# Weight loads split and interleaved with the lookup-table loads, with the pad memset and the dense-weight sum moved on the Vector queue

A Trainium2 kernel in raw Bass, reviewed for correctness before it was run.

## The reference

~~~python
import numpy as np
import jax
import jax.numpy as jnp
def _softmax(x, axis=-1):
    return jax.nn.softmax(x, axis=axis)
def _gelu(x):
    return jax.nn.gelu(x, approximate=True)
def _silu(x):
    return jax.nn.silu(x)
def _sigmoid(x):
    return jax.nn.sigmoid(x)
def _layernorm(x, axis=-1, eps=1e-05):
    m = jnp.mean(x, axis=axis, keepdims=True)
    v = jnp.var(x, axis=axis, keepdims=True)
    return (x - m) / jnp.sqrt(v + eps)
def _scatter_add(tgt, idx, src, axis=0):
    return tgt.at[idx].add(src)
def _segment_sum(src, seg, n):
    return jax.ops.segment_sum(src, seg, n)
kernel_name = 'mk_dlrm_tower_d1_rec_r8_d6fb11'
def setup_inputs(seed: int=0):
    np.random.seed(seed)
    _w = jnp.asarray
    def _rec_inputs():
        import jax
        import jax.numpy as jnp
        _tk = jax.random.key(seed)
        ids = jnp.stack([jax.random.randint(jax.random.fold_in(_tk, 200 + f), (512,), 0, v, jnp.int32) for f, v in enumerate([12500, 12500, 1250, 1000, 1000, 125000, 1250, 1000, 1000, 12500, 12500, 1000, 12500, 12500, 12500, 12500, 1250, 12500, 1250, 1000, 1000, 1000, 1000, 1000, 1000, 1000])], axis=1)
        tbl_0 = 0.05 * jax.random.normal(jax.random.fold_in(_tk, 500 + 0), (12500, 128), jnp.float32)
        tbl_1 = 0.05 * jax.random.normal(jax.random.fold_in(_tk, 500 + 1), (12500, 128), jnp.float32)
        tbl_2 = 0.05 * jax.random.normal(jax.random.fold_in(_tk, 500 + 2), (1250, 128), jnp.float32)
        tbl_3 = 0.05 * jax.random.normal(jax.random.fold_in(_tk, 500 + 3), (1000, 128), jnp.float32)
        tbl_4 = 0.05 * jax.random.normal(jax.random.fold_in(_tk, 500 + 4), (1000, 128), jnp.float32)
        tbl_5 = 0.05 * jax.random.normal(jax.random.fold_in(_tk, 500 + 5), (125000, 128), jnp.float32)
        tbl_6 = 0.05 * jax.random.normal(jax.random.fold_in(_tk, 500 + 6), (1250, 128), jnp.float32)
        tbl_7 = 0.05 * jax.random.normal(jax.random.fold_in(_tk, 500 + 7), (1000, 128), jnp.float32)
        tbl_8 = 0.05 * jax.random.normal(jax.random.fold_in(_tk, 500 + 8), (1000, 128), jnp.float32)
        tbl_9 = 0.05 * jax.random.normal(jax.random.fold_in(_tk, 500 + 9), (12500, 128), jnp.float32)
        tbl_10 = 0.05 * jax.random.normal(jax.random.fold_in(_tk, 500 + 10), (12500, 128), jnp.float32)
        tbl_11 = 0.05 * jax.random.normal(jax.random.fold_in(_tk, 500 + 11), (1000, 128), jnp.float32)
        tbl_12 = 0.05 * jax.random.normal(jax.random.fold_in(_tk, 500 + 12), (12500, 128), jnp.float32)
        tbl_13 = 0.05 * jax.random.normal(jax.random.fold_in(_tk, 500 + 13), (12500, 128), jnp.float32)
        tbl_14 = 0.05 * jax.random.normal(jax.random.fold_in(_tk, 500 + 14), (12500, 128), jnp.float32)
        tbl_15 = 0.05 * jax.random.normal(jax.random.fold_in(_tk, 500 + 15), (12500, 128), jnp.float32)
        tbl_16 = 0.05 * jax.random.normal(jax.random.fold_in(_tk, 500 + 16), (1250, 128), jnp.float32)
        tbl_17 = 0.05 * jax.random.normal(jax.random.fold_in(_tk, 500 + 17), (12500, 128), jnp.float32)
        tbl_18 = 0.05 * jax.random.normal(jax.random.fold_in(_tk, 500 + 18), (1250, 128), jnp.float32)
        tbl_19 = 0.05 * jax.random.normal(jax.random.fold_in(_tk, 500 + 19), (1000, 128), jnp.float32)
        tbl_20 = 0.05 * jax.random.normal(jax.random.fold_in(_tk, 500 + 20), (1000, 128), jnp.float32)
        tbl_21 = 0.05 * jax.random.normal(jax.random.fold_in(_tk, 500 + 21), (1000, 128), jnp.float32)
        tbl_22 = 0.05 * jax.random.normal(jax.random.fold_in(_tk, 500 + 22), (1000, 128), jnp.float32)
        tbl_23 = 0.05 * jax.random.normal(jax.random.fold_in(_tk, 500 + 23), (1000, 128), jnp.float32)
        tbl_24 = 0.05 * jax.random.normal(jax.random.fold_in(_tk, 500 + 24), (1000, 128), jnp.float32)
        tbl_25 = 0.05 * jax.random.normal(jax.random.fold_in(_tk, 500 + 25), (1000, 128), jnp.float32)
        _rk = jax.random.fold_in(_tk, 7)
        r_dense_features = -0.000520686 + 1.00062 * jax.random.normal(jax.random.fold_in(_rk, 101), (512, 128), jnp.float32)
        W_top1 = 0.0405887 * jax.random.normal(jax.random.fold_in(_tk, 801), (607, 512), jnp.float32)
        W_top2 = 0.0441942 * jax.random.normal(jax.random.fold_in(_tk, 802), (512, 256), jnp.float32)
        W_top3 = 0.0625 * jax.random.normal(jax.random.fold_in(_tk, 803), (256, 1), jnp.float32)
        b_top1 = jnp.zeros((512,), jnp.float32)
        b_top2 = jnp.zeros((256,), jnp.float32)
        return (r_dense_features, ids, tbl_0, tbl_1, tbl_2, tbl_3, tbl_4, tbl_5, tbl_6, tbl_7, tbl_8, tbl_9, tbl_10, tbl_11, tbl_12, tbl_13, tbl_14, tbl_15, tbl_16, tbl_17, tbl_18, tbl_19, tbl_20, tbl_21, tbl_22, tbl_23, tbl_24, tbl_25, W_top1, b_top1, W_top2, b_top2, W_top3)
    r_dense_features, ids, tbl_0, tbl_1, tbl_2, tbl_3, tbl_4, tbl_5, tbl_6, tbl_7, tbl_8, tbl_9, tbl_10, tbl_11, tbl_12, tbl_13, tbl_14, tbl_15, tbl_16, tbl_17, tbl_18, tbl_19, tbl_20, tbl_21, tbl_22, tbl_23, tbl_24, tbl_25, W_top1, b_top1, W_top2, b_top2, W_top3 = _rec_inputs()
    def _L0_rec_setup():
        import jax, jax.numpy as jnp
        import numpy as np
        B, F, D = (2048, 26, 128)
        key = jax.random.key(seed)
        k1, k2 = jax.random.split(key)
        dense_features = jax.random.normal(k1, (B, D), dtype=jnp.float32)
        sparse_values = jax.random.normal(k2, (B, F, D), dtype=jnp.float32)
        return {'dense_features': dense_features, 'sparse_values': sparse_values}
    _L0_rec_all = _L0_rec_setup()
    _L0_rec_in = {k: v for k, v in _L0_rec_all.items() if k in ()}
    del _L0_rec_all
    return {'r_dense_features': r_dense_features, 'ids': ids, 'tbl_0': tbl_0, 'tbl_1': tbl_1, 'tbl_2': tbl_2, 'tbl_3': tbl_3, 'tbl_4': tbl_4, 'tbl_5': tbl_5, 'tbl_6': tbl_6, 'tbl_7': tbl_7, 'tbl_8': tbl_8, 'tbl_9': tbl_9, 'tbl_10': tbl_10, 'tbl_11': tbl_11, 'tbl_12': tbl_12, 'tbl_13': tbl_13, 'tbl_14': tbl_14, 'tbl_15': tbl_15, 'tbl_16': tbl_16, 'tbl_17': tbl_17, 'tbl_18': tbl_18, 'tbl_19': tbl_19, 'tbl_20': tbl_20, 'tbl_21': tbl_21, 'tbl_22': tbl_22, 'tbl_23': tbl_23, 'tbl_24': tbl_24, 'tbl_25': tbl_25, 'W_top1': W_top1, 'b_top1': b_top1, 'W_top2': W_top2, 'b_top2': b_top2, 'W_top3': W_top3}
def reference(r_dense_features, ids, tbl_0, tbl_1, tbl_2, tbl_3, tbl_4, tbl_5, tbl_6, tbl_7, tbl_8, tbl_9, tbl_10, tbl_11, tbl_12, tbl_13, tbl_14, tbl_15, tbl_16, tbl_17, tbl_18, tbl_19, tbl_20, tbl_21, tbl_22, tbl_23, tbl_24, tbl_25, W_top1, b_top1, W_top2, b_top2, W_top3):
    import jax
    import jax.numpy as jnp
    def _L0_rec_ref(dense_features, sparse_values):
        import jax, jax.numpy as jnp
        import numpy as np
        B, F, D = (2048, 26, 128)
        sd = jnp.einsum('bfd,bd->bf', sparse_values, dense_features)
        ss = jnp.einsum('bfd,bgd->bfg', sparse_values, sparse_values)
        iu, ju = jnp.triu_indices(F, k=1)
        pairs = ss[:, iu, ju]
        return jnp.concatenate([dense_features, sd, pairs], axis=1)
    e = jnp.stack([tbl_0[ids[:, 0]], tbl_1[ids[:, 1]], tbl_2[ids[:, 2]], tbl_3[ids[:, 3]], tbl_4[ids[:, 4]], tbl_5[ids[:, 5]], tbl_6[ids[:, 6]], tbl_7[ids[:, 7]], tbl_8[ids[:, 8]], tbl_9[ids[:, 9]], tbl_10[ids[:, 10]], tbl_11[ids[:, 11]], tbl_12[ids[:, 12]], tbl_13[ids[:, 13]], tbl_14[ids[:, 14]], tbl_15[ids[:, 15]], tbl_16[ids[:, 16]], tbl_17[ids[:, 17]], tbl_18[ids[:, 18]], tbl_19[ids[:, 19]], tbl_20[ids[:, 20]], tbl_21[ids[:, 21]], tbl_22[ids[:, 22]], tbl_23[ids[:, 23]], tbl_24[ids[:, 24]], tbl_25[ids[:, 25]]], axis=1)
    z = _L0_rec_ref(r_dense_features, e)
    z = z.reshape(z.shape[0], -1)
    h = jnp.concatenate([z, r_dense_features], axis=1)
    h = jnp.maximum(h @ W_top1 + b_top1, 0.0)
    h = jnp.maximum(h @ W_top2 + b_top2, 0.0)
    y = h @ W_top3
    return y
_drawn_inputs = setup_inputs
def setup_inputs(seed=0):
    import zlib
    import numpy as np
    out = dict(_drawn_inputs(seed))
    spreads = {'b_top1': (0.0, 0.1), 'b_top2': (0.0, 0.1)}
    factors = {}
    for name, (base, spread) in spreads.items():
        noise = np.random.default_rng([zlib.crc32(name.encode()), seed]).standard_normal(out[name].shape)
        drawn = base * np.exp(spread * noise) if base else spread * noise
        out[name] = jnp.asarray(drawn.astype(out[name].dtype))
    for name, factor in factors.items():
        out[name] = (out[name] * factor).astype(out[name].dtype)
    return out
~~~

## The kernel before

This version passed the check below.

~~~python
import concourse.bass as bass
from concourse import mybir
from contextlib import ExitStack
P = 128
B = 512
D = 128
F = 26
H1, H2 = 512, 256
CHUNKS = B // P
LOOKUP = [3, 4, 7, 8, 11, 19, 20, 21]
LROWS = 1000
KL = 8
RP = LROWS // KL
GATHER = [f for f in range(F) if f not in LOOKUP]
SLOT_FIELDS = GATHER + LOOKUP
NG, NL = len(GATHER), len(LOOKUP)
DENSE = F
SLOTS = 32
GROUPS = -(-NG // 4)
GROUP_AT = [NG - NG * (GROUPS - g) // GROUPS for g in range(GROUPS + 1)]
GROUP_OF = [g for g in range(GROUPS) for _ in range(GROUP_AT[g], GROUP_AT[g + 1])]
NJ = F
QS = 32
MM = 4
PARTS = QS // MM
FOLDW = 40
FOLD = 12
ZROWS = 14
NPAIR = F * (F - 1) // 2
NZ = F + NPAIR
KEPT = 2
WARM = 14
KZ = NZ // 3
ROWBUFS = 3
HOT = 12
KV = 6
def interaction_rows():
    pair_row, n = {}, D + F
    for i in range(F):
        for j in range(i + 1, F):
            pair_row[i, j] = n
            n += 1
    rows = []
    for r in range(ZROWS):
        for c in range(F):
            j = F - r
            if r == 0:
                rows.append(D + SLOT_FIELDS[c])
            elif c < j:
                a, b = SLOT_FIELDS[c], SLOT_FIELDS[j]
                rows.append(pair_row[min(a, b), max(a, b)])
            elif r <= FOLD:
                a, b = SLOT_FIELDS[c - j], SLOT_FIELDS[r]
                rows.append(pair_row[min(a, b), max(a, b)])
    return rows
def schedule():
    cost = {"lookup": 3.5, "gram": 0.8, "pairs": 0.3, "dense1": 0.9, "layer1": 2.6, "layer2": 1.7, "layer3": 0.4}
    turns = [("turn", c, g) for c in range(CHUNKS) for g in range(GROUPS)]
    order, clock, done = [], 7.0, 0
    def ready(n):
        return 5.0 + 1.04 * (n // GROUPS * NG + GROUP_AT[n % GROUPS + 1])
    main = [("lookup", q) for q in range(NL)] + [("dense",)]
    for c in range(CHUNKS):
        main += [("gram", c, h) for h in range(PARTS)] + [("flip", c)]
        main += [("layer2", c - 1)] * (c > 0) + [("dense1", c), ("pairs", c)] + [("layer3", c - 1)] * (c > 0)
        main += [("layer1", c)]
    main += [("layer2", c), ("layer3", c)]
    for s in main:
        needed = (s[1] + 1) * GROUPS if s[0] == "gram" and s[2] == 0 else 0
        kept = {"gram": KEPT, "flip": KEPT, "layer2": KEPT, "dense1": KEPT, "pairs": KEPT - 1}.get(s[0], 0)
        here = 0
        while done < len(turns) and (done < needed or (done + kept < len(turns) and ready(done + kept) <= clock
                                                       and here < 2)):
            clock = max(clock, ready(done)) + 0.4
            order.append(turns[done])
            done += 1
            here += 1
        order.append(s)
        clock += cost.get(s[0], 0)
    return order
ORDER = schedule()
RING = {}
RBANKS = GBANKS = 3
for _s in ORDER:
    if _s[0] in ("dense", "turn", "pairs", "layer2", "layer3"):
        RING[_s] = len(RING)
def build(nc, ids_gather, ids_lookup, row_ids, identity, dense, tables, w_pairs, w_dense, w2, w3, b1, b2, out):
    f32, f32r, i32 = mybir.dt.float32, mybir.dt.float32r, mybir.dt.int32
    ALU = mybir.AluOpType
    ACT = mybir.ActivationFunctionType
    with ExitStack() as ctx:
        def sb(name, shape, dt=f32):
            return ctx.enter_context(nc.sbuf_tensor(name, shape, dt))
        def pb(name, shape):
            return ctx.enter_context(nc.psum_tensor(name, shape, f32))
        def sem(name):
            return ctx.enter_context(nc.semaphore(name))
        featT = sb("featT", [P, B, SLOTS])
        rows = sb("rows", [P, ROWBUFS, NG, D])
        idx = sb("idx", [P, CHUNKS, NG], i32)
        want = sb("want", [P, NL, B], i32)
        rowid = sb("rowid", [P, KL])
        ident = sb("ident", [P, P])
        dense_rows = sb("dense_rows", [P, CHUNKS, D])
        denseT = sb("denseT", [P, CHUNKS, 4, QS])
        table = sb("table", [P, 2, KL, D])
        high = sb("high", [P, 2, KL, D], f32r)
        low = sb("low", [P, 2, KL, D], f32r)
        hot = sb("hot", [P, HOT, B], f32r)
        apart = sb("apart", [P, KL - KV, B])
        wp = sb("wp", [P, 3, H1])
        wd = sb("wd", [P, 2, H1])
        wds = sb("wds", [P, H1])
        w2s = sb("w2s", [P, H1 // P, H2])
        w3s = sb("w3s", [P, H2 // P])
        b1s = sb("b1s", [P, H1 // P])
        b2s = sb("b2s", [P, H2 // P])
        gram_rows = sb("gram_rows", [P, 2, QS, NJ])
        flipped = sb("flipped", [P, NJ, FOLDW])
        inter = sb("inter", [P, 2, ZROWS, F])
        interT = sb("interT", [P, 2, 3, P])
        hid1 = sb("hid1", [P, 2, H1 // P, P])
        hid2 = sb("hid2", [P, 2, H2 // P, P])
        y = sb("y", [1, B])
        idle = sb("idle", [P, B], mybir.dt.bfloat16)
        ring = [pb(f"ring{i}", [P, 512]) for i in range(RBANKS)]
        gram = [pb(f"gram{i}", [P, MM, P]) for i in range(GBANKS)]
        wide = [pb(f"wide{i}", [P, 512]) for i in range(2)]
        idx_loaded = sem("idx_loaded")
        want_loaded = [sem(f"want_loaded{q}") for q in range(NL)]
        rowid_loaded = sem("rowid_loaded")
        ident_loaded = sem("ident_loaded")
        dense_loaded = sem("dense_loaded")
        table_loaded = [sem(f"table_loaded{q}") for q in range(NL)]
        wp_loaded = sem("wp_loaded")
        wd_loaded = sem("wd_loaded")
        w2_loaded = sem("w2_loaded")
        small_loaded = sem("small_loaded")
        gathered = [[sem(f"gathered{c}_{g}") for g in range(GROUPS)] for c in range(CHUNKS)]
        idle_zero = sem("idle_zero")
        pads_zero = sem("pads_zero")
        wds_ready = sem("wds_ready")
        hot_dve = sem("hot_dve")
        hot_act = sem("hot_act")
        apart_done = sem("apart_done")
        high_ready = sem("high_ready")
        low_ready = sem("low_ready")
        hot_used = sem("hot_used")
        looked_up = sem("looked_up")
        ring_full = sem("ring_full")
        ring_dve = sem("ring_dve")
        ring_act = sem("ring_act")
        gram_full = sem("gram_full")
        gram_dve = sem("gram_dve")
        gram_act = sem("gram_act")
        flip_done = sem("flip_done")
        fold_done = sem("fold_done")
        inter_ready = sem("inter_ready")
        wide0_full = sem("wide0_full")
        wide1_full = sem("wide1_full")
        hid1_act = sem("hid1_act")
        hid1_dve = sem("hid1_dve")
        stored = sem("stored")
        block = ctx.enter_context(nc.Block())
        last_chunk_entry = {c: RING[("turn", c, GROUPS - 1)] for c in range(CHUNKS)}
        def wait_ring_out(eng, n):
            eng.wait_ge(ring_act if n % 2 else ring_dve, n // 2 + 1)
        def halves(q):
            return q + 2
        def steps_of(q):
            return [slice(0, KL // 2), slice(KL // 2, KL)] if q == 0 else [slice(0, KL)]
        @block.sync
        def _(sp):
            sp.dma_start(idx[:], ids_gather).then_inc(idx_loaded, 16)
            def load_table(q):
                if q >= 2:
                    sp.wait_ge(high_ready, halves(q - 2))
                    sp.wait_ge(low_ready, halves(q - 2))
                src = tables[SLOT_FIELDS[NG + q]].rearrange("(p k) d -> p k d", k=KL)
                sp.dma_start(table[0:112, q % 2], src[0:112]).then_inc(table_loaded[q], 16)
                sp.dma_start(table[112:RP, q % 2], src[112:RP]).then_inc(table_loaded[q], 16)
                sp.dma_start(want[:, q, :], ids_lookup[:, q, :]).then_inc(want_loaded[q], 16)
            load_table(0)
            sp.dma_start(rowid[:], row_ids).then_inc(rowid_loaded, 16)
            load_table(1)
            sp.dma_start(ident[:], identity).then_inc(ident_loaded, 16)
            sp.dma_start(dense_rows[:], dense.rearrange("(c p) d -> p c d", p=P)).then_inc(dense_loaded, 16)
            for q in range(2, NL):
                load_table(q)
            sp.dma_start(wp[0:KZ], w_pairs).then_inc(wp_loaded, 16)
            sp.dma_start(wd[:], w_dense).then_inc(wd_loaded, 16)
            sp.dma_start(w2s[:], w2.rearrange("(k p) n -> p k n", p=P)).then_inc(w2_loaded, 16)
            sp.dma_start(w3s[:], w3).then_inc(small_loaded, 16)
            sp.dma_start(b1s[:], b1).then_inc(small_loaded, 16)
            sp.dma_start(b2s[:], b2).then_inc(small_loaded, 16)
            wait_ring_out(sp, RING[("layer3", CHUNKS - 1)])
            wait_ring_out(sp, RING[("layer3", CHUNKS - 2)])
            sp.dma_start(out, y[:]).then_inc(stored, 16)
            sp.wait_ge(stored, 16)
        @block.gpsimd
        def _(pool):
            pool.wait_ge(idx_loaded, 16)
            for c in range(CHUNKS):
                for f in range(NG):
                    if c >= ROWBUFS and f in GROUP_AT:
                        pool.wait_ge(ring_full, RING[("turn", c - ROWBUFS, GROUP_OF[f])] + 1)
                    pool.indirect_dma_start(
                        rows[:, c % ROWBUFS, f, :], None, tables[GATHER[f]],
                        bass.IndirectOffsetOnAxis(ap=idx[:, c, f:f + 1], axis=0),
                    ).then_inc(gathered[c][GROUP_OF[f]], 16)
        @block.tensor
        def _(pe):
            def ring_bank(s):
                n = RING[s]
                if n >= RBANKS:
                    wait_ring_out(pe, n - RBANKS)
                return ring[n % RBANKS]
            def do_dense():
                pe.wait_ge(ident_loaded, 16)
                pe.wait_ge(dense_loaded, 16)
                bank = ring_bank(("dense",))
                for c in range(CHUNKS):
                    last = nc.tensor.transpose(bank[:, c * P:(c + 1) * P], dense_rows[:, c, :], ident[:])
                last.then_inc(ring_full, 1)
            def do_turn(c, g):
                bank = ring_bank(("turn", c, g))
                if (c, g) == (0, 0):
                    pe.wait_ge(ident_loaded, 16)
                pe.wait_ge(gathered[c][g], 16 * (GROUP_AT[g + 1] - GROUP_AT[g]))
                for e, f in enumerate(range(GROUP_AT[g], GROUP_AT[g + 1])):
                    last = nc.tensor.transpose(bank[:, e * P:(e + 1) * P], rows[:, c % ROWBUFS, f, :], ident[:])
                last.then_inc(ring_full, 1)
            def do_lookup(q):
                if q >= 2:
                    pe.wait_ge(looked_up, q - 1)
                for k in range(KL):
                    if k == 0 or (q == 0 and k == KL // 2):
                        ready = halves(q) - (q == 0 and k == 0)
                        pe.wait_ge(high_ready, ready)
                        pe.wait_ge(low_ready, ready)
                    if k < KV:
                        pe.wait_ge(hot_dve, q * KV + k + 1)
                    else:
                        pe.wait_ge(hot_act, q * (KL - KV) + k - KV + 1)
                    mov = hot[0:RP, (q * KL + k) % HOT, :]
                    nc.tensor.matmul(wide[q % 2][:], high[0:RP, q % 2, k, :], mov, start=(k == 0), stop=False)
                    nc.tensor.matmul(wide[q % 2][:], low[0:RP, q % 2, k, :], mov, start=False,
                                     stop=(k == KL - 1)).then_inc(hot_used, 1)
            def do_gram(c, h):
                n = c * PARTS + h
                if h == 0:
                    wait_ring_out(pe, last_chunk_entry[c])
                    wait_ring_out(pe, last_chunk_entry[c] - 1)
                    if c == 0:
                        wait_ring_out(pe, RING[("dense",)])
                        pe.wait_ge(looked_up, NL)
                        pe.wait_ge(pads_zero, 1)
                if n >= GBANKS:
                    pe.wait_ge(gram_dve, n - GBANKS + 1)
                    pe.wait_ge(gram_act, n - GBANKS + 1)
                for m in range(MM):
                    s = c * P + 4 * (h * MM + m)
                    last = nc.tensor.matmul(gram[n % GBANKS][:, m, 0:4 * NJ],
                                            featT[:, s:s + 4, :].rearrange("p s j -> p (s j)"),
                                            featT[:, s:s + 4, 1:1 + NJ], start=True, stop=True)
                last.then_inc(gram_full, 1)
            def do_pairs(c):
                bank = ring_bank(("pairs", c))
                pe.wait_ge(inter_ready, c + 1)
                z = inter[:, c % 2].rearrange("p r j -> p (r j)")
                for t in range(3):
                    last = nc.tensor.transpose(bank[0:KZ, t * P:(t + 1) * P], z[:, t * KZ:(t + 1) * KZ], ident[:])
                last.then_inc(ring_full, 1)
            def do_dense1(c):
                if c == 0:
                    pe.wait_ge(wds_ready, 1)
                    pe.wait_ge(looked_up, NL)
                for m in range(H1 // P):
                    if c >= 1 and m == 0:
                        pe.wait_ge(hid1_act, c)
                    if c >= 1 and m == 2:
                        pe.wait_ge(hid1_dve, c)
                    nc.tensor.matmul(wide[m // 2][:, (m % 2) * P:(m % 2 + 1) * P], wds[:, m * P:(m + 1) * P],
                                     denseT[:, c].rearrange("p s g -> p (s g)"),
                                     start=(m % 2 == 0), stop=False, skip_group_check=True)
            def do_layer1(c):
                if c == 0:
                    pe.wait_ge(wp_loaded, 16)
                wait_ring_out(pe, RING[("pairs", c)])
                for m in range(H1 // P):
                    for t in range(3):
                        last = nc.tensor.matmul(wide[m // 2][:, (m % 2) * P:(m % 2 + 1) * P],
                                                wp[0:KZ, t, m * P:(m + 1) * P], interT[0:KZ, c % 2, t, :],
                                                start=False, stop=(t == 2), skip_group_check=True)
                    if m % 2:
                        last.then_inc([wide0_full, wide1_full][m // 2], 1)
            def do_layer2(c):
                bank = ring_bank(("layer2", c))
                if c == 0:
                    pe.wait_ge(w2_loaded, 16)
                for k in range(H1 // P):
                    if k == 0:
                        pe.wait_ge(hid1_act, c + 1)
                    if k == 2:
                        pe.wait_ge(hid1_dve, c + 1)
                    for m in range(H2 // P):
                        last = nc.tensor.matmul(bank[:, m * P:(m + 1) * P], w2s[:, k, m * P:(m + 1) * P],
                                                hid1[:, c % 2, k, :], start=(k == 0 and m == 0),
                                                stop=(k == H1 // P - 1), skip_group_check=True)
                last.then_inc(ring_full, 1)
            def do_layer3(c):
                bank = ring_bank(("layer3", c))
                if c == 0:
                    pe.wait_ge(small_loaded, 48)
                wait_ring_out(pe, RING[("layer2", c)])
                for k in range(H2 // P):
                    last = nc.tensor.matmul(bank[0:1, 0:P], w3s[:, k:k + 1], hid2[:, c % 2, k, :],
                                            start=(k == 0), stop=(k == H2 // P - 1))
                last.then_inc(ring_full, 1)
            steps = {"dense": do_dense, "turn": do_turn, "lookup": do_lookup, "gram": do_gram,
                     "pairs": do_pairs, "dense1": do_dense1, "layer1": do_layer1, "layer2": do_layer2, "layer3": do_layer3}
            pe.wait_ge(idle_zero, 1)
            for _ in range(WARM):
                nc.tensor.matmul(wide[1][:], idle[:, 0:P], idle[:], start=True, stop=True)
            for kind, *at in ORDER:
                if kind in steps:
                    steps[kind](*at)
        def feat_slots(c, g):
            return featT[:, c * P:(c + 1) * P, GROUP_AT[g]:GROUP_AT[g + 1]].rearrange("p b j -> p j b")
        def turned(bank, g):
            return bank[:, 0:(GROUP_AT[g + 1] - GROUP_AT[g]) * P].rearrange("p (j b) -> p j b", b=P)
        def by_remainder(bank):
            return bank[:].rearrange("p (c g s) -> p c s g", c=CHUNKS, s=4)
        @block.scalar
        def _(act):
            def split_high(q):
                act.wait_ge(table_loaded[q], 32)
                if q >= 2:
                    act.wait_ge(hot_used, KL * (q - 1))
                for ks in steps_of(q):
                    nc.scalar.activation(high[0:RP, q % 2, ks], table[0:RP, q % 2, ks], ACT.Copy).then_inc(high_ready, 1)
            def make_hot(q):
                if q == 0:
                    act.wait_ge(rowid_loaded, 16)
                act.wait_ge(want_loaded[q], 16)
                if q:
                    act.wait_ge(hot_act, q * (KL - KV))
                for k in range(KV, KL):
                    nc.scalar.activation(apart[0:RP, k - KV], want[0:RP, q, :], ACT.Abs, bias=rowid[0:RP, k:k + 1],
                                         scale=-1.0).then_inc(apart_done, 1)
                for k in range(KV, KL):
                    n = q * KL + k
                    if n >= HOT:
                        act.wait_ge(hot_used, n - HOT + 1)
                    act.wait_ge(apart_done, q * (KL - KV) + k - KV + 1)
                    nc.scalar.activation(hot[0:RP, n % HOT, :], apart[0:RP, k - KV], ACT.Relu, bias=1.0, scale=-1.0
                                         ).then_inc(hot_act, 1)
            split_high(0)
            make_hot(0)
            for s in ORDER:
                kind, at = s[0], s[1:]
                if kind == "lookup":
                    q, = at
                    if q + 1 < NL:
                        split_high(q + 1)
                        make_hot(q + 1)
                    act.wait_ge(hot_used, KL * (q + 1))
                    nc.scalar.activation(featT[:, :, NG + q], wide[q % 2][:], ACT.Copy).then_inc(looked_up, 1)
                elif kind == "gram":
                    c, h = at
                    n = c * PARTS + h
                    act.wait_ge(gram_full, n + 1)
                    if c >= 2 and h == 0:
                        act.wait_ge(flip_done, c - 1)
                    for s4 in range(2):
                        part = slice(s4 * QS, (s4 + 1) * QS)
                        last = nc.scalar.activation(gram_rows[part, c % 2, h * MM:(h + 1) * MM, :],
                                                    gram[n % GBANKS][part, :, s4 * NJ:(s4 + 1) * NJ], ACT.Copy)
                    last.then_inc(gram_act, 1)
                elif kind == "layer1":
                    c, = at
                    if c == 0:
                        act.wait_ge(small_loaded, 48)
                    act.wait_ge(wide0_full, c + 1)
                    if c >= 2:
                        act.wait_ge(ring_full, RING[("layer2", c - 2)] + 1)
                    for m in range(2):
                        last = nc.scalar.activation(hid1[:, c % 2, m, :], wide[0][:, m * P:(m + 1) * P],
                                                    ACT.Relu, bias=b1s[:, m:m + 1])
                    last.then_inc(hid1_act, 1)
                elif s in RING and RING[s] % 2:
                    n = RING[s]
                    bank = ring[n % RBANKS]
                    act.wait_ge(ring_full, n + 1)
                    if kind == "dense":
                        nc.scalar.activation(featT[:, :, DENSE], bank[:], ACT.Copy)
                        nc.scalar.activation(denseT[:], by_remainder(bank), ACT.Copy).then_inc(ring_act, 1)
                    elif kind == "turn":
                        nc.scalar.activation(feat_slots(*at), turned(bank, at[1]),
                                             ACT.Copy).then_inc(ring_act, 1)
                    elif kind == "pairs":
                        c, = at
                        if c >= 2:
                            act.wait_ge(wide1_full, c - 1)
                        nc.scalar.activation(interT[0:KZ, c % 2], bank[0:KZ, 0:3 * P].rearrange("p (t b) -> p t b", b=P),
                                             ACT.Copy).then_inc(ring_act, 1)
                    elif kind == "layer2":
                        c, = at
                        if c >= 2:
                            act.wait_ge(ring_full, RING[("layer3", c - 2)] + 1)
                        for m in range(H2 // P):
                            last = nc.scalar.activation(hid2[:, c % 2, m, :], bank[:, m * P:(m + 1) * P],
                                                        ACT.Relu, bias=b2s[:, m:m + 1])
                        last.then_inc(ring_act, 1)
                    elif kind == "layer3":
                        c, = at
                        nc.scalar.activation(y[0:1, c * P:(c + 1) * P].rearrange("o (g s) -> o s g", s=4),
                                             bank[0:1, 0:P].rearrange("o (s g) -> o s g", s=4),
                                             ACT.Copy).then_inc(ring_act, 1)
        @block.vector
        def _(dve):
            def make_hot(q):
                if q == 0:
                    dve.wait_ge(rowid_loaded, 16)
                dve.wait_ge(want_loaded[q], 16)
                for k in range(KV):
                    n = q * KL + k
                    if n >= HOT:
                        dve.wait_ge(hot_used, n - HOT + 1)
                    nc.vector.tensor_scalar(hot[0:RP, n % HOT, :], want[0:RP, q, :], rowid[0:RP, k:k + 1], None,
                                            ALU.is_equal).then_inc(hot_dve, 1)
                    if k == 1:
                        split_low(q)
            def split_low(q):
                if q >= 2:
                    dve.wait_ge(hot_used, KL * (q - 1))
                for n, ks in enumerate(steps_of(q)):
                    dve.wait_ge(high_ready, halves(q) - len(steps_of(q)) + n + 1)
                    nc.vector.tensor_tensor(low[0:RP, q % 2, ks], table[0:RP, q % 2, ks],
                                            high[0:RP, q % 2, ks].bitcast(f32), ALU.subtract).then_inc(low_ready, 1)
            nc.vector.memset(idle[:], 0.0).then_inc(idle_zero, 1)
            make_hot(0)
            for s in ORDER:
                kind, at = s[0], s[1:]
                if kind == "lookup":
                    q, = at
                    if q + 1 < NL:
                        make_hot(q + 1)
                    if q == NL - 1:
                        nc.vector.memset(featT[:, :, DENSE + 1:SLOTS], 0.0).then_inc(pads_zero, 1)
                        dve.wait_ge(wd_loaded, 16)
                        nc.vector.tensor_tensor(wds[:], wd[:, 0, :], wd[:, 1, :], ALU.add).then_inc(wds_ready, 1)
                elif kind == "gram":
                    c, h = at
                    n = c * PARTS + h
                    dve.wait_ge(gram_full, n + 1)
                    if c >= 2 and h == 0:
                        dve.wait_ge(flip_done, c - 1)
                    for s4 in range(2, 4):
                        part = slice(s4 * QS, (s4 + 1) * QS)
                        last = nc.vector.tensor_copy(gram_rows[part, c % 2, h * MM:(h + 1) * MM, :],
                                                     gram[n % GBANKS][part, :, s4 * NJ:(s4 + 1) * NJ])
                    last.then_inc(gram_dve, 1)
                elif kind == "flip":
                    c, = at
                    dve.wait_ge(gram_act, PARTS * (c + 1))
                    dve.wait_ge(gram_dve, PARTS * (c + 1))
                    if c >= 1:
                        dve.wait_ge(inter_ready, c)
                    nc.vector.transpose(flipped[:, :, 0:SLOTS], gram_rows[:, c % 2].rearrange("p g j -> p j g")
                                        ).then_inc(flip_done, 1)
                    dve.wait_ge(flip_done, c + 1)
                    flat = flipped[:].rearrange("p j i -> p (j i)")
                    first = (F - 2) * FOLDW + F - 1
                    fold_out = flat[:, first:first + 1]
                    fold_out = bass.AP(tensor=fold_out.tensor, offset=fold_out.offset,
                                       ap=[list(fold_out.ap[0]), [-(FOLDW + 1), FOLD], [1, FOLD]])
                    nc.vector.tensor_copy(fold_out, flipped[:, 0:FOLD, 0:FOLD]).then_inc(fold_done, 1)
                    dve.wait_ge(fold_done, c + 1)
                    if c >= 2:
                        dve.wait_ge(ring_full, RING[("pairs", c - 2)] + 1)
                    lo = NJ - ZROWS
                    nc.vector.tensor_copy(inter[:, c % 2], flipped[:, NJ - 1:lo - 1:-1, 0:F]).then_inc(inter_ready, 1)
                elif kind == "layer1":
                    c, = at
                    if c == 0:
                        dve.wait_ge(small_loaded, 48)
                    dve.wait_ge(wide1_full, c + 1)
                    if c >= 2:
                        dve.wait_ge(ring_full, RING[("layer2", c - 2)] + 1)
                    for m in range(2, 4):
                        last = nc.vector.tensor_scalar(hid1[:, c % 2, m, :], wide[1][:, (m - 2) * P:(m - 1) * P],
                                                       b1s[:, m:m + 1], 0.0, ALU.add, ALU.max)
                    last.then_inc(hid1_dve, 1)
                elif s in RING and RING[s] % 2 == 0:
                    n = RING[s]
                    bank = ring[n % RBANKS]
                    dve.wait_ge(ring_full, n + 1)
                    if kind == "dense":
                        nc.vector.tensor_copy(featT[:, :, DENSE], bank[:])
                        nc.vector.tensor_copy(denseT[:], by_remainder(bank)).then_inc(ring_dve, 1)
                    elif kind == "turn":
                        nc.vector.tensor_copy(feat_slots(*at), turned(bank, at[1])
                                              ).then_inc(ring_dve, 1)
                    elif kind == "pairs":
                        c, = at
                        if c >= 2:
                            dve.wait_ge(wide1_full, c - 1)
                        nc.vector.tensor_copy(interT[0:KZ, c % 2], bank[0:KZ, 0:3 * P].rearrange("p (t b) -> p t b", b=P)
                                              ).then_inc(ring_dve, 1)
                    elif kind == "layer2":
                        c, = at
                        if c >= 2:
                            dve.wait_ge(ring_full, RING[("layer3", c - 2)] + 1)
                        for m in range(H2 // P):
                            last = nc.vector.tensor_scalar(hid2[:, c % 2, m, :], bank[:, m * P:(m + 1) * P],
                                                           b2s[:, m:m + 1], 0.0, ALU.add, ALU.max)
                        last.then_inc(ring_dve, 1)
                    elif kind == "layer3":
                        c, = at
                        nc.vector.tensor_copy(y[0:1, c * P:(c + 1) * P].rearrange("o (g s) -> o s g", s=4),
                                              bank[0:1, 0:P].rearrange("o (s g) -> o s g", s=4)).then_inc(ring_dve, 1)
def kernel(**inputs):
    import numpy as np
    import concourse.bacc as bacc
    from concourse.bass_utils import run_bass_kernel_spmd
    ids = np.asarray(inputs["ids"])
    w1 = np.asarray(inputs["W_top1"])
    arrays = {
        "ids_gather": ids[:, GATHER].reshape(CHUNKS, P, NG).transpose(1, 0, 2),
        "ids_lookup": ids[:, LOOKUP].T[None],
        "row_ids": np.pad(np.arange(LROWS, dtype=np.float32).reshape(RP, KL), ((0, P - RP), (0, 0)), constant_values=-1),
        "identity": np.eye(P, dtype=np.float32),
        "dense": inputs["r_dense_features"],
        "w_pairs": w1[interaction_rows()].reshape(3, KZ, H1).transpose(1, 0, 2),
        "w_dense": np.stack([w1[0:D], w1[D + NZ:]], axis=1),
        "w2": inputs["W_top2"],
        "w3": np.asarray(inputs["W_top3"]).reshape(H2 // P, P).T,
        "b1": np.asarray(inputs["b_top1"]).reshape(H1 // P, P).T,
        "b2": np.asarray(inputs["b_top2"]).reshape(H2 // P, P).T,
    }
    for f in range(F):
        arrays[f"tbl_{f}"] = inputs[f"tbl_{f}"]
    arrays = {name: np.ascontiguousarray(a) for name, a in arrays.items()}
    nc = bacc.Bacc("TRN2", target_bir_lowering=False, num_devices=1)
    aps = {name: nc.dram_tensor(name, a.shape, mybir.dt.from_np(a.dtype), kind="ExternalInput").ap()
           for name, a in arrays.items()}
    out = nc.dram_tensor("out", (1, B), mybir.dt.float32, kind="ExternalOutput").ap()
    build(nc, aps["ids_gather"], aps["ids_lookup"].to_broadcast([P, NL, B]), aps["row_ids"], aps["identity"], aps["dense"],
          [aps[f"tbl_{f}"] for f in range(F)], aps["w_pairs"], aps["w_dense"], aps["w2"], aps["w3"],
          aps["b1"], aps["b2"], out)
    r = run_bass_kernel_spmd(nc, [arrays], core_ids=[0])
    return r.results[0]["out"].reshape(B, 1)
~~~

## The change

The large weight transfers used to queue behind all eight lookup tables. They are now cut into seven smaller pieces and, with the three small loads, dealt out among the table loads, so that all but the last can land while the SP queue would otherwise wait for a table buffer. The zero fill of featT's pad slots moves to the start of the Vector program. The sum of the two dense weight blocks moves behind the first gram evacuation, off the path from the last lookup to the first gram matmul.

~~~diff
--- before.py
+++ after.py
@@ -184,16 +184,17 @@
             sp.dma_start(rowid[:], row_ids).then_inc(rowid_loaded, 16)
             load_table(1)
             sp.dma_start(ident[:], identity).then_inc(ident_loaded, 16)
             sp.dma_start(dense_rows[:], dense.rearrange("(c p) d -> p c d", p=P)).then_inc(dense_loaded, 16)
+            w2_rows = w2.rearrange("(k p) n -> p k n", p=P)
+            weights = [(wp[0:KZ, t], w_pairs[:, t], wp_loaded) for t in range(3)]
+            weights += [(wd[:, t], w_dense[:, t], wd_loaded) for t in range(2)]
+            weights += [(w2s[:, 2 * t:2 * t + 2], w2_rows[:, 2 * t:2 * t + 2], w2_loaded) for t in range(2)]
+            weights += [(w3s[:], w3, small_loaded), (b1s[:], b1, small_loaded), (b2s[:], b2, small_loaded)]
             for q in range(2, NL):
                 load_table(q)
-            sp.dma_start(wp[0:KZ], w_pairs).then_inc(wp_loaded, 16)
-            sp.dma_start(wd[:], w_dense).then_inc(wd_loaded, 16)
-            sp.dma_start(w2s[:], w2.rearrange("(k p) n -> p k n", p=P)).then_inc(w2_loaded, 16)
-            sp.dma_start(w3s[:], w3).then_inc(small_loaded, 16)
-            sp.dma_start(b1s[:], b1).then_inc(small_loaded, 16)
-            sp.dma_start(b2s[:], b2).then_inc(small_loaded, 16)
+                for to, what, loaded in weights[q - 2::NL - 2]:
+                    sp.dma_start(to, what).then_inc(loaded, 16)
             wait_ring_out(sp, RING[("layer3", CHUNKS - 1)])
             wait_ring_out(sp, RING[("layer3", CHUNKS - 2)])
             sp.dma_start(out, y[:]).then_inc(stored, 16)
             sp.wait_ge(stored, 16)
@@ -284,9 +285,9 @@
                                      denseT[:, c].rearrange("p s g -> p (s g)"),
                                      start=(m % 2 == 0), stop=False, skip_group_check=True)
             def do_layer1(c):
                 if c == 0:
-                    pe.wait_ge(wp_loaded, 16)
+                    pe.wait_ge(wp_loaded, 48)
                 wait_ring_out(pe, RING[("pairs", c)])
                 for m in range(H1 // P):
                     for t in range(3):
                         last = nc.tensor.matmul(wide[m // 2][:, (m % 2) * P:(m % 2 + 1) * P],
@@ -296,9 +297,9 @@
                         last.then_inc([wide0_full, wide1_full][m // 2], 1)
             def do_layer2(c):
                 bank = ring_bank(("layer2", c))
                 if c == 0:
-                    pe.wait_ge(w2_loaded, 16)
+                    pe.wait_ge(w2_loaded, 32)
                 for k in range(H1 // P):
                     if k == 0:
                         pe.wait_ge(hid1_act, c + 1)
                     if k == 2:
@@ -438,19 +439,16 @@
                     dve.wait_ge(high_ready, halves(q) - len(steps_of(q)) + n + 1)
                     nc.vector.tensor_tensor(low[0:RP, q % 2, ks], table[0:RP, q % 2, ks],
                                             high[0:RP, q % 2, ks].bitcast(f32), ALU.subtract).then_inc(low_ready, 1)
             nc.vector.memset(idle[:], 0.0).then_inc(idle_zero, 1)
+            nc.vector.memset(featT[:, :, DENSE + 1:SLOTS], 0.0).then_inc(pads_zero, 1)
             make_hot(0)
             for s in ORDER:
                 kind, at = s[0], s[1:]
                 if kind == "lookup":
                     q, = at
                     if q + 1 < NL:
                         make_hot(q + 1)
-                    if q == NL - 1:
-                        nc.vector.memset(featT[:, :, DENSE + 1:SLOTS], 0.0).then_inc(pads_zero, 1)
-                        dve.wait_ge(wd_loaded, 16)
-                        nc.vector.tensor_tensor(wds[:], wd[:, 0, :], wd[:, 1, :], ALU.add).then_inc(wds_ready, 1)
                 elif kind == "gram":
                     c, h = at
                     n = c * PARTS + h
                     dve.wait_ge(gram_full, n + 1)
@@ -460,8 +458,11 @@
                         part = slice(s4 * QS, (s4 + 1) * QS)
                         last = nc.vector.tensor_copy(gram_rows[part, c % 2, h * MM:(h + 1) * MM, :],
                                                      gram[n % GBANKS][part, :, s4 * NJ:(s4 + 1) * NJ])
                     last.then_inc(gram_dve, 1)
+                    if n == 0:
+                        dve.wait_ge(wd_loaded, 32)
+                        nc.vector.tensor_tensor(wds[:], wd[:, 0, :], wd[:, 1, :], ALU.add).then_inc(wds_ready, 1)
                 elif kind == "flip":
                     c, = at
                     dve.wait_ge(gram_act, PARTS * (c + 1))
                     dve.wait_ge(gram_dve, PARTS * (c + 1))
~~~

## The check

The check is the build for the chip, then a run in the instruction-level simulator with its race detector on. The run must end, and the outputs must be finite and agree with the reference within bounds. The ways it can end:

A. it passes
B. a data race: two accesses to the same memory (SBUF, PSUM or DRAM) that nothing orders, a PSUM bank conflict among them
C. a semaphore race: a wait that different increments can meet, or an increment or clear that is not ordered with a wait and can change what the wait sees
D. deadlock or hang: instructions wait on each other for ever, whether the build finds the cycle, the simulator stops, or the run times out
E. NaN or inf turns up in an output or on the way
F. wrong values: finite, but they differ from the reference by more than the check allows
G. a read of memory that was never written or still holds another tile's data, or an access out of bounds
H. the build refuses the kernel: no space, an operand or instruction that the hardware rules do not allow, or a check of the builder such as low-precision accumulation
I. the chip stops the program with an error

## The review, before the run

**Coverage of the dealt list.** `weights` has 3 + 2 + 2 + 3 = 10 entries. `weights[q - 2::NL - 2]` with NL = 8 has stride 6. It gives q=2: 0,6; q=3: 1,7; q=4: 2,8; q=5: 3,9; q=6: 4; q=7: 5. Every entry is issued exactly once.

**Increments against waits.**
- `wp_loaded` gets 3 × 16 and is waited at 48 in `do_layer1`.
- `wd_loaded` gets 2 × 16 and is waited at 32 on Vector.
- `w2_loaded` gets 2 × 16 and is waited at 32 in `do_layer2`.
- `small_loaded` still gets 3 × 16, and its three waits (tensor, scalar, vector) still ask for 48.

Each wait is for the full total, so no partial set of DMA completions can satisfy it. The old kernel already used this form with `table_loaded[q]` at 32 and `small_loaded` at 48. No stale 16 is left behind, since every reader of these four semaphores asks for the new total.

**Shapes.** `wp[0:KZ, t]` and `w_pairs[:, t]` are both [117, 512]. `wd[:, t]` and `w_dense[:, t]` are [128, 512]. Both slices of `w2s` and `w2_rows` are [128, 2, 256]. The pieces tile the old destinations without overlap, dtypes match, and these buffers have no other writer.

**Deadlock on SP.** Weight pieces now sit behind `sp.wait_ge(high_ready, halves(q - 2))` and the matching `low_ready` wait. ACT and Vector produce those from tables, `want` and `hot`, and none of that work waits on a weight. The second `wd` piece follows `load_table(6)`, which needs only `halves(4)` = 6 of each. The last piece (first half of `w2s`) follows `load_table(7)`. The lookup pipeline therefore drains whatever the weights do.

**Pad memset.** It writes `featT[:, :, DENSE + 1:SLOTS]`, slots 27 to 31. Turns write slots 0 to 17, lookups 18 to 25 and dense slot 26, so nothing overwrites the zeros. Only the stationary gram operand reads them, after `pe.wait_ge(pads_zero, 1)`. The memset is unordered with ACT writes to neighbouring slots. The old position had the same relation with the last lookup copies into `featT[:, :, NG + q]`, and the bytes are disjoint.

**Ordering lost by the early `pads_zero`.** The old increment came after `make_hot(7)`, so PE's wait also covered earlier Vector work. This place deserves the least trust. The first gram needs three kinds of data from other engines:
- The turns are covered by `wait_ring_out(pe, last_chunk_entry[c])` and the same call on that entry minus 1. Adjacent ring numbers have opposite parity, so one names Vector and the other ACT.
- The dense slot and `denseT` are covered by the wait on `RING[("dense",)]`.
- The lookup slots are covered by `pe.wait_ge(looked_up, NL)`.

Nothing relied on the accidental ordering. The gram banks have no earlier user, and `wide` is released by `looked_up`.

**`wds`.** Vector waits `wd_loaded` at 32, adds, and increments `wds_ready` once, because `n == 0` holds only for c=0, h=0. PE waits for it in `do_dense1(0)`, which follows all eight grams of chunk 0 in `ORDER`. Vector has already incremented `gram_dve` before this block, so the h=3 gram, which needs `gram_dve` ≥ 1, is not held in a cycle. Both add inputs start at partition 0, so there is no quadrant mismatch.

**PSUM.** Bank use is unchanged. The gram split between ACT (partitions 0–63) and Vector (64–127) stays on separate quadrants, as the Trainium skill's "PSUM — Partial Sum Buffer" page requires.

**Numerics and uninitialised reads.** Same arithmetic on the same data. Pads, `wds`, `wp`, `wd` and `w2s` are all written before their ordered reads.

Chances: A 95%, B 1.5%, C 0.5%, D 1%, E 0.2%, F 0.5%, G 0.5%, H 0.7%, I 0.1%.
Forecast: A

## The result

The version passed the check.

## Which parts matter

Each of these was run through the same check:

- the change without its part at lines 188 to 195 (from `for q in range(2, NL):`) of the kernel before: deadlocked ("DeadlockException: Deadlock detected! / simulate(): machine quiescent with 27 timeline(s) still parked — deadlock: /   core 0 I-1172: parked on SemWait { wait: SyncWait { sync_type: semaphore, id: 157, ant_name: Some("gram_full"), wait_mode: sem_ge_imm, wait_value: Some(5), wait_reg: None }, receive_overhead_ns: 8 }")
- the change without its part at lines 288 to 288 (from `pe.wait_ge(wp_loaded, 16)`) of the kernel before: failed with a semaphore race ("SemaphoreRace: PE (I-683) waits for semaphore $120 wp_loaded >= 16, which can be met by SP (I-67) (incremented it to 16) and also by SP (I-81) (incremented it to 48): on hardware the wait may pass after either.")
- the change without its part at lines 449 to 452 (from `if q == NL - 1:`) of the kernel before: passed the check

## Why

**Split loads against their waits.** The ten entries of `weights` are dealt by `weights[q - 2::NL - 2]` with stride 6. Every entry is issued once: two each at q = 2 to 5, one each at q = 6 and 7.

`wp_loaded` ends at 48, `wd_loaded` at 32, `w2_loaded` at 32 and `small_loaded` at 48. Each reader asks for exactly that total: `pe.wait_ge(wp_loaded, 48)`, `dve.wait_ge(wd_loaded, 32)`, `pe.wait_ge(w2_loaded, 32)`, and the three unchanged waits on `small_loaded` for 48. Two runs show that increments and waits must move together.

**Wait left low.** With `pe.wait_ge(wp_loaded, 16)` kept, the check reports a semaphore race. The wait can be met by the increment to 16 and also by the one to 48. Layer 1 reads all three `wp[0:KZ, t, ...]` slices, so passing at 16 would not show that the other pieces had landed. The same slip on `w2_loaded` was not run.

**Loads left whole.** With the old SP loop restored and the new waits kept, `wd_loaded` stops at 16, and the check reports a deadlock.
- Vector evacuates gram 0 of chunk 0, raises `gram_dve` to 1, and then stands at `dve.wait_ge(wd_loaded, 32)`. Its evacuation of gram 1 comes later in its program.
- On PE, `do_gram(0, 4)` has n = 4. It needs `gram_dve` ≥ 4 - 3 + 1 = 2, which only that later evacuation gives.
- The printed wait, `gram_full` ≥ 5, is the one a gram evacuation makes at n = 4. Vector stops before it, so it is ACT's. ACT waits for PE, PE for Vector, and Vector for an increment that nobody issues.

The message prints only the `gram_full` wait. The places of Vector and PE come from the code. Worked through, `schedule()` puts no turn among the grams of chunk 0, so no ring wait stands between grams 0 and 4 on PE.

**Why the new Vector wait is safe here.** The two `wd` pieces are issued after `load_table(5)` and `load_table(6)`. Those wait only for `high_ready` and `low_ready` at `halves(q - 2)`, which the lookup work raises without any weight or gram. So `wd_loaded` reaches 32 whatever the grams do. Had a `wd` piece been placed behind SP's final ring waits for layer 3, the cycle would have closed (not run).

**`wds`.** It is written once, under `if n == 0:`, and increments `wds_ready`. PE waits for that in `do_dense1(0)`, which stands after all eight grams of chunk 0 in `ORDER`.

**Pad fill.** The memset writes slots 27 to 31. Turns, lookups and the dense copy fill slots 0 to 26, so no later write covers the zeros. Gram 0 still waits `pe.wait_ge(pads_zero, 1)`. It also waits for the last two turn entries, the dense entry and `looked_up`, so nothing depended on the old, later increment.

**Not settled.** The run without the part at lines 449 to 452 passed. Read literally, it fills the pads twice and adds `wds` twice, with `dve.wait_ge(wd_loaded, 16)` before the first sum. It shows that deleting those lines is not what correctness rests on. Nothing printed explains why that wait at 16 drew no report when the one on `wp_loaded` did, so the pass does not prove such a wait safe.

## On a chip

The pass does not show whether the interleaved weight pieces shorten the run on a chip, where they share the same 16 DMA engines with the tables and gathers; no timing was shown. The full-total waits should carry over, since the Trainium skill's page "DMA: Bandwidth & Descriptors" says that only the full count means all data has landed and that completion is not first-in, first-out per issuing engine.

## The review in hindsight

The review was right, and the step that decided it was the table of totals with the sentence "Each wait is for the full total, so no partial set of DMA completions can satisfy it." Both failing runs break exactly that match, one from the waiting side and one from the issuing side.

Two steps were less exact. On `wds` it stopped at "the h=3 gram, which needs `gram_dve` ≥ 1". The gram that Vector's new wait really holds back is h=4, which needs `gram_dve` ≥ 2, as the deadlocked run shows. The conclusion stood because its SP paragraph had shown that the `wd` pieces wait on lookup work alone.

It also called the early memset "unordered with ACT writes to neighbouring slots". ACT's first write to `featT` is the lookup 0 copy, which waits for `hot_used`. PE raises that only after `hot_dve`, which Vector raises after the memset. An order therefore exists, and disjoint bytes were not the only protection.

## What to carry to other kernels

When one DMA is split into several on the same semaphore, recompute the total and raise every wait to it in the same edit. The `wp_loaded` wait left low was reported as a semaphore race (an added low wait on `wd_loaded` was not), and a wait raised without the extra DMAs ended in deadlock. When a wait moves into the middle of an engine's stream, find the later steps that the other engines need from that engine, and check that what the wait needs is issued without any of them. The deadlock message may name a wait two engines away from the missing increment.
